# A change to a kernel

A Trainium2 kernel in raw Bass. Each change is traced through the code before it is run; then its result is given, and at the end why.

## The inputs

The reference program's inputs, by name, type and shape:

~~~text
dense_ctx: float32 [512, 16]
ids: int32 [512, 39]
tbl_0: float32 [12500, 32]
tbl_1: float32 [12500, 32]
tbl_2: float32 [12500, 32]
tbl_3: float32 [1250, 32]
tbl_4: float32 [1000, 32]
tbl_5: float32 [12500, 32]
tbl_6: float32 [12500, 32]
tbl_7: float32 [125000, 32]
tbl_8: float32 [1250, 32]
tbl_9: float32 [1250, 32]
tbl_10: float32 [1250, 32]
tbl_11: float32 [125000, 32]
tbl_12: float32 [12500, 32]
tbl_13: float32 [12500, 32]
tbl_14: float32 [12500, 32]
tbl_15: float32 [125000, 32]
tbl_16: float32 [1250, 32]
tbl_17: float32 [125000, 32]
tbl_18: float32 [1000, 32]
tbl_19: float32 [125000, 32]
tbl_20: float32 [1000, 32]
tbl_21: float32 [1250, 32]
tbl_22: float32 [12500, 32]
tbl_23: float32 [1250, 32]
tbl_24: float32 [1250, 32]
tbl_25: float32 [125000, 32]
tbl_26: float32 [1250, 32]
tbl_27: float32 [12500, 32]
tbl_28: float32 [1000, 32]
tbl_29: float32 [12500, 32]
tbl_30: float32 [1250, 32]
tbl_31: float32 [1000, 32]
tbl_32: float32 [12500, 32]
tbl_33: float32 [12500, 32]
tbl_34: float32 [1250, 32]
tbl_35: float32 [12500, 32]
tbl_36: float32 [1000, 32]
tbl_37: float32 [1250, 32]
tbl_38: float32 [12500, 32]
W_top1: float32 [416, 512]
b_top1: float32 [512]
W_top2: float32 [512, 256]
b_top2: float32 [256]
W_top3: float32 [256, 1]
L0_rec_W0: float32 [1521, 200]
L0_rec_W1: float32 [3900, 200]
L0_rec_W2: float32 [3900, 200]
L0_rec_b0: float32 [200]
L0_rec_b1: float32 [200]
L0_rec_b2: float32 [200]
~~~

## The kernel

This version passes the check below.

~~~python
B, F, D, DENSE = 512, 39, 32, 16
P = 128
UNITS, HALF = 200, 100
CHUNKS = B // P
DB = 2
COLS = DB * P
BLOCKS = CHUNKS * D // DB
MG, NGRP = 5, 25
KT = MG * NGRP
J = (F + MG - 1) // MG
G = HALF // NGRP
KLAST = (F - MG * (J - 1)) * NGRP
SHIFTS = (F + 1) // 2
SPT = 3
K0 = SPT * F
T0 = (SHIFTS + SPT - 1) // SPT
K0LAST = (SHIFTS - SPT * (T0 - 1)) * F
PARTS = 3 * F + 1
TG = 4
QA = J * G // TG
QB = (T0 + TG - 1) // TG
OFFSETS = 2 * QA + QB
TILES = T0 + 2 * J * G
ZF_SLOTS, ZH_SLOTS, ZL_SLOTS = 3, 4, 3
SUB_D = 8
SUB_BLOCKS = SUB_D // DB
SUBS = D // SUB_D
SUM_A_AT, SUM_B_AT, SUM_C_AT = 12, 14, 4
HE_LEAD = 3
ZL_LAG = 2
XT_COPY_AT, A3_COPY_AT, XB_COPY_AT = 5, 6, 12
HR_LEAD = 5
TENSOR_FILLS = {0: ("T",), 1: ("A3",), 2: (0,), 3: (1,), 4: (2,), 5: (3,),
                8: ("X0",), 9: ("X1",), 10: ("X2",), 11: ("X3",)}
POOL_LOW = {0, 2, 4, 6, 7, 9, 11, 13, 15, 17}
def offset_of(kind, q):
    return {"A": 0, "B": QA, "C": QA + QB}[kind] + q
def kind_at(o):
    if o < QA:
        return "A", o
    if o < QA + QB:
        return "B", o - QA
    return "C", o - QA - QB
def exists(kind, i):
    return {"A": 0 <= i <= BLOCKS - 1, "B": -1 <= i <= BLOCKS - 2, "C": 1 <= i <= BLOCKS}[kind]
def build_counts():
    z, low_pool, low_dve, hr, order = {}, {}, {}, {}, []
    for i in range(-1, BLOCKS + 1):
        for o in range(OFFSETS):
            kind, q = kind_at(o)
            if not exists(kind, i):
                continue
            z[kind, i, q] = len(z) + 1
            if o in POOL_LOW:
                low_pool[kind, i, q] = len(low_pool) + 1
            else:
                low_dve[kind, i, q] = len(low_dve) + 1
            if kind != "B" and q % 2 == 0:
                hr[kind, i, q // 2] = len(hr) + 1
                order.append((kind, i, q // 2))
    return z, low_pool, low_dve, hr, order
def build(nc, ids, tables, w0_direct, w0_swapped, w1, w2, sel_in, identity_in, w_top1, w_top1_dense,
          b_top1, w_top2, b_top2, w_top3, dense_t, out):
    import concourse.bass as bass
    from concourse import mybir
    from contextlib import ExitStack
    f32, f32r = mybir.dt.float32, mybir.dt.float32r
    bf16, i32 = mybir.dt.bfloat16, mybir.dt.int32
    ALU, ACT = mybir.AluOpType, mybir.ActivationFunctionType
    Z, LOWP, LOWD, HRN, HR_ORDER = build_counts()
    N_GRANULES = len(Z)
    POOL_SET = set(LOWP)
    class Step:
        def __init__(self, rep, expr=None):
            self.rep, self.expr = rep, expr
        def has(self, kind, di=0):
            return exists(kind, self.rep + di)
        def count(self, f):
            if self.expr is None:
                return f(self.rep)
            slope = (f(self.rep + 6) - f(self.rep)) // 6
            return self.expr * slope + (f(self.rep) - slope * self.rep)
    def run_steps(engine, step, first, unroll, last=BLOCKS + 1):
        for i in range(-1, first):
            step(Step(i))
        assert (BLOCKS - 1 - first) % unroll == 0
        with engine.Fori(0, (BLOCKS - 1 - first) // unroll) as turn:
            for k in range(unroll):
                step(Step(first + k, turn * unroll + (first + k)))
        for i in range(BLOCKS - 1, last + 1):
            step(Step(i))
    with ExitStack() as ctx:
        def sb(name, shape, dt=f32):
            return ctx.enter_context(nc.sbuf_tensor(name, shape, dt))
        def sem(name):
            return ctx.enter_context(nc.semaphore(name))
        weights = sb("weights", [P, TILES, 2 * UNITS], f32r)
        xb = sb("x_repeated", [P, 3, J, COLS])
        zf = sb("z_full", [P, ZF_SLOTS, TG, COLS])
        zh = sb("z_high", [P, ZH_SLOTS, TG, COLS], f32r)
        zl = sb("z_low", [P, ZL_SLOTS, TG, COLS], f32r)
        a3 = sb("x_three_times", [P, COLS])
        sel = sb("selection", [P, J + 1 + T0, KT], bf16)
        xt3 = sb("x_parts_transposed", [P, COLS], bf16)
        px = sb("x_parts", [P, 2, DB * PARTS], bf16)
        sum_a = sb("sum_a", [P, 2, DB, UNITS])
        sum_bc = sb("sum_bc", [P, DB, UNITS])
        he = sb("hidden_repeated", [P, 2, DB, KT])
        pooled = sb("pooled", [P, CHUNKS, 2 * UNITS])
        ident = sb("ident", [P, P])
        identb = sb("identb", [P, P], bf16)
        xg = sb("x_gathered", [P, F, D])
        p3 = sb("x_split", [P, SUB_BLOCKS, DB * PARTS], bf16)
        idx = sb("idx", [P, CHUNKS, F], i32)
        parts_dram = nc.dram_tensor("x_parts_dram", [BLOCKS, P, DB * PARTS], bf16, kind="Internal").ap()
        acc = [ctx.enter_context(nc.psum_tensor(f"acc{s}", [P, DB, 512], f32)) for s in range(2)]
        hr_ps = ctx.enter_context(nc.psum_tensor("hr_ps", [P, 2, 512], f32))
        sel_ps = ctx.enter_context(nc.psum_tensor("sel_ps", [P, 2, 512], f32))
        xb_flat = xb[:, :, :, :].rearrange("p a j c -> p (a j c)")
        zf_flat = zf[:, :, :, :].rearrange("p a j c -> p (a j c)")
        GW = J * UNITS
        stage = [xb_flat[:, s * GW:(s + 1) * GW].rearrange("p (t o) -> p t o", o=UNITS) for s in range(3)]
        stage.append(zf_flat[:, 0:GW].rearrange("p (t o) -> p t o", o=UNITS))
        w1t = xb_flat[0:HALF, 0:4 * 512].rearrange("p (k n) -> p k n", k=4)
        w2t = xb_flat[:, 2048:3072].rearrange("p (k n) -> p k n", k=4)
        w3t = xb_flat[:, 3072:3074]
        b1t = xb_flat[:, 3074:3078]
        b2t = xb_flat[:, 3078:3080]
        ht = xb_flat[0:HALF, 3080:5128].rearrange("p (k n) -> p k n", k=4)
        h2 = xb_flat[:, 3080:4104].rearrange("p (k n) -> p k n", k=2)
        h1 = zf_flat[:, 0:2048].rearrange("p (k n) -> p k n", k=4)
        denset = zf_flat[0:DENSE, 2048:2560]
        w1d = zf_flat[0:DENSE, 2560:3072]
        y_row = xb_flat[0:1, 5200:5712]
        const_loaded = sem("const_loaded")
        ids_loaded = sem("ids_loaded")
        stage_loaded = [sem(f"stage_loaded{s}") for s in range(4)]
        w_added = sem("w_added")
        w_high = sem("w_high")
        w_low = sem("w_low")
        identb_ready = sem("identb_ready")
        filled = sem("filled")
        pooled_zero = sem("pooled_zero")
        gathered = sem("gathered")
        split_step = sem("split_step")
        parts_stored = sem("parts_stored")
        px_loaded = [sem(f"px_loaded{s}") for s in range(2)]
        sel_done = sem("sel_done")
        sel_copied = sem("sel_copied")
        bt_half = sem("bt_half")
        he_done = sem("he_done")
        hr_done = sem("hr_done")
        z_done = sem("z_done")
        zh_done = sem("zh_done")
        low_pool = sem("low_pool")
        low_dve = sem("low_dve")
        pe_used = sem("pe_used")
        lo_copied = {k: sem(f"lo_copied_{k}") for k in "ABC"}
        sum_done = {k: sem(f"sum_done_{k}") for k in "ABC"}
        pooled_step = sem("pooled_step")
        pooled_done = {k: sem(f"pooled_done_{k}") for k in "ABC"}
        top_loaded = sem("top_loaded")
        top_t = sem("top_t")
        top_copied = sem("top_copied")
        top_mm = sem("top_mm")
        top_act = sem("top_act")
        out_stored = sem("out_stored")
        ended = {"A": lambda i: i + 1, "B": lambda i: i + 2, "C": lambda i: i}
        def phase_set(kind, i):
            return (3 * i + {"A": 1, "B": 2, "C": 3}[kind]) % 2
        def tiles_of(kind, q):
            if kind == "B":
                return [(t - TG * q, t, K0 + 1 if t == 0 else (K0LAST if t == T0 - 1 else K0),
                         K0LAST if t == T0 - 1 else K0) for t in range(TG * q, min(T0, TG * q + TG))]
            base = T0 + (J * G if kind == "C" else 0)
            rows = []
            for u in range(TG):
                j = TG * (q % 2) + u
                k = KLAST if j == J - 1 else KT
                rows.append((u, base + J * (q // 2) + j, KT + 1 if (q, j) == (0, 0) else k, k))
            return rows
        def before(kind, di, q):
            o = offset_of(kind, q) + OFFSETS * di - ZL_LAG
            k, r = kind_at(o % OFFSETS)
            return k, o // OFFSETS, r
        block = ctx.enter_context(nc.Block())
        @block.sync
        def _(sp):
            sp.dma_start(idx[:, :, :], ids).then_inc(ids_loaded, 16)
            sp.dma_start(stage[0][0:K0 + 1, 0:T0, :], w0_direct).then_inc(stage_loaded[0], 16)
            sp.dma_start(stage[1][0:K0 + 1, 0:T0, :], w0_swapped).then_inc(stage_loaded[1], 16)
            sp.dma_start(sel[0:PARTS, :, :], sel_in).then_inc(const_loaded, 16)
            sp.dma_start(ident[:, :], identity_in).then_inc(const_loaded, 16)
            for n in range(2 * G):
                s = (n + 2) % 4
                if n >= 2:
                    sp.wait_ge(w_high, max(1, n - 2))
                    sp.wait_ge(w_low, max(1, n - 2))
                src = (w1, w2)[n // G]
                g = n % G
                sp.dma_start(stage[s][0:KT + 1, 0:J, :], src[:, J * g:J * (g + 1), :]).then_inc(stage_loaded[s], 16)
            def load_parts(i, k):
                sp.dma_start(px[:, k % 2, :], parts_dram[bass.ds(i, 1), :, :].rearrange("k b n -> b (k n)")
                             ).then_inc(px_loaded[k % 2], 16)
            for k in range(4):
                if k == 0:
                    sp.wait_ge(parts_stored, 16)
                if k >= 2:
                    sp.wait_ge(sel_done, 10 * (k - 2) + 1)
                load_parts(k, k)
            with sp.Fori(1, BLOCKS // 4) as turn:
                sp.wait_ge(parts_stored, turn * 16 + 16)
                for k in range(4):
                    sp.wait_ge(sel_done, turn * 40 + (10 * (k - 2) + 1))
                    load_parts(turn * 4 + k, k)
            sp.wait_ge(z_done, N_GRANULES)
            sp.wait_ge(zh_done, N_GRANULES)
            sp.wait_ge(low_pool, len(LOWP))
            sp.wait_ge(low_dve, len(LOWD))
            for dst, src in ((w1t, w_top1), (w1d, w_top1_dense), (denset, dense_t), (b1t, b_top1), (w2t, w_top2),
                             (b2t, b_top2), (w3t, w_top3)):
                sp.dma_start(dst, src).then_inc(top_loaded, 16)
            sp.wait_ge(top_act, 7)
            sp.dma_start(out.rearrange("b o -> o b"), y_row).then_inc(out_stored, 16)
            sp.wait_ge(out_stored, 16)
        @block.gpsimd
        def _(pool):
            chain = [0]
            def link(ins):
                chain[0] += 1
                ins.then_inc(split_step, 1)
                pool.wait_ge(split_step, chain[0])
            def gather(c, fields):
                for f in fields:
                    pool.indirect_dma_start(xg[:, f, :], None, tables[f],
                                            bass.IndirectOffsetOnAxis(idx[:, c, f:f + 1], 0)).then_inc(gathered, 16)
            def split(c, s):
                n = c * SUBS + s
                if n:
                    pool.wait_ge(parts_stored, 16 * n)
                x = xg[:, :, SUB_D * s:SUB_D * (s + 1)]
                parts = p3[:, :, :].rearrange("p k (e n) -> p (k e) n", e=DB)
                for part in range(3):
                    y = parts[:, :, F * part:F * (part + 1)].rearrange("p d f -> p f d")
                    link(pool.tensor_copy(y, x))
                    if part < 2:
                        link(pool.tensor_tensor(x, x, y, ALU.subtract))
                pool.dma_start(parts_dram[n * SUB_BLOCKS:(n + 1) * SUB_BLOCKS, :, :].rearrange("k b n -> b k n"),
                               p3[:, :, :]).then_inc(parts_stored, 16)
            pool.wait_ge(ids_loaded, 16)
            gather(0, range(F))
            link(pool.memset(p3[:, :, :], 1.0))
            pool.wait_ge(gathered, 16 * F)
            for s in range(SUBS):
                split(0, s)
            def low_part(st, kind, di, q):
                z = lambda i: Z[kind, i + di, q]
                slot_of = Z[kind, st.rep + di, q] - 1
                pool.wait_ge(zh_done, st.count(z))
                if Z[kind, st.rep + di, q] > ZL_SLOTS:
                    pool.wait_ge(pe_used, st.count(lambda i: z(i) - ZL_SLOTS))
                n = len(tiles_of(kind, q))
                pool.tensor_tensor(zl[0:KT, slot_of % ZL_SLOTS, 0:n, :], zf[0:KT, slot_of % ZF_SLOTS, 0:n, :],
                                   zh[0:KT, slot_of % ZH_SLOTS, 0:n, :].bitcast(f32),
                                   ALU.subtract).then_inc(low_pool, 1)
            def step(st):
                for o in range(OFFSETS):
                    kind, q = kind_at(o)
                    lk, ldi, lq = before(kind, 0, q)
                    if st.has(lk, ldi) and (lk, st.rep + ldi, lq) in POOL_SET:
                        low_part(st, lk, ldi, lq)
                if st.expr is None and 0 <= st.rep < 5 * (CHUNKS - 1):
                    c, part = st.rep // 5 + 1, st.rep % 5
                    if part < 3:
                        if part == 0:
                            pool.wait_ge(split_step, chain[0])
                        gather(c, range(13 * part, 13 * part + 13))
                    else:
                        pool.wait_ge(gathered, 16 * F * (c + 1))
                        split(c, 2 * (part - 3))
                        split(c, 2 * (part - 3) + 1)
            run_steps(pool, step, 15, 2)
            pool.wait_ge(parts_stored, 16 * CHUNKS * SUBS)
        @block.scalar
        def _(act):
            act.wait_ge(const_loaded, 32)
            act.activation(identb[:, :], ident[:, :], ACT.Copy).then_inc(identb_ready, 1)
            act.wait_ge(w_added, 1)
            act.activation(weights[0:K0 + 1, 0:T0, 0:UNITS], stage[0][0:K0 + 1, 0:T0, :], ACT.Copy).then_inc(w_high, 1)
            for n in range(2 * G):
                s = (n + 2) % 4
                act.wait_ge(stage_loaded[s], 16 * (1 + (n + 2) // 4))
                act.activation(weights[0:KT + 1, T0 + J * n:T0 + J * (n + 1), 0:UNITS], stage[s][0:KT + 1, :, :],
                               ACT.Copy).then_inc(w_high, 1)
            act.wait_ge(w_low, 1 + 2 * G)
            act.wait_ge(filled, 1)
            def high_part(st, kind, q):
                z = lambda i: Z[kind, i, q]
                n0 = Z[kind, st.rep, q]
                act.wait_ge(z_done, st.count(z))
                if n0 > ZH_SLOTS:
                    act.wait_ge(pe_used, st.count(lambda i: z(i) - ZH_SLOTS))
                n = len(tiles_of(kind, q))
                act.activation(zh[0:KT, (n0 - 1) % ZH_SLOTS, 0:n, :], zf[0:KT, (n0 - 1) % ZF_SLOTS, 0:n, :],
                               ACT.Copy).then_inc(zh_done, 1)
            def copy_small(st, kind, di):
                if not st.has(kind, di):
                    return
                i = st.rep + di
                act.wait_ge(pe_used, st.count(lambda i: Z[kind, i + di, (QB if kind == "B" else QA) - 1]))
                if kind == "A":
                    dst = sum_a[:, i % 2, :, :]
                    if i >= 2:
                        act.wait_ge(pooled_done["A"], st.count(lambda i: ended["A"](i + di - 2)))
                        act.wait_ge(he_done, st.count(lambda i: HRN["C", i + di - 1, G - 1]))
                elif kind == "B":
                    dst = sum_bc[:, :, :]
                    if i >= 2:
                        act.wait_ge(pooled_done["C"], st.count(lambda i: ended["C"](i + di - 1)))
                    elif i >= 0:
                        act.wait_ge(pooled_done["B"], ended["B"](i - 1))
                        act.wait_ge(he_done, HRN["A", i, G - 1])
                else:
                    dst = sum_bc[:, :, :]
                    act.wait_ge(pooled_done["B"], st.count(lambda i: min(ended["B"](i + di), BLOCKS)))
                    if exists("A", i + 1):
                        act.wait_ge(he_done, st.count(lambda i: HRN["A", i + di + 1, G - 1]))
                act.activation(dst, acc[phase_set(kind, i)][:, :, UNITS:2 * UNITS], ACT.Copy).then_inc(lo_copied[kind], 1)
            def repeat_hidden(st, kind, di, g):
                if not st.has(kind, di):
                    return
                i = st.rep + di
                n0 = HRN[kind, i, g]
                if kind == "A":
                    act.wait_ge(sum_done["B"], st.count(lambda i: ended["B"](i + di - 1)))
                    v = sum_bc[:, :, NGRP * g:NGRP * (g + 1)]
                else:
                    act.wait_ge(sum_done["A"], st.count(lambda i: ended["A"](i + di - 1)))
                    v = sum_a[:, (i - 1) % 2, :, NGRP * g:NGRP * (g + 1)]
                if n0 > 2:
                    act.wait_ge(hr_done, st.count(lambda i: HRN[kind, i + di, g] - 2))
                act.activation(he[:, g % 2, :, :].rearrange("p e (r n) -> p e r n", r=MG),
                               v.unsqueeze(2).to_broadcast([P, DB, MG, NGRP]), ACT.Relu).then_inc(he_done, 1)
            def copy_parts(st):
                if st.has("B"):
                    act.wait_ge(sel_done, st.count(lambda i: 10 * (i + 1) + 1))
                    act.activation(xt3[0:PARTS, :], sel_ps[0:PARTS, 0, 0:COLS // 2].bitcast(bf16),
                                   ACT.Copy).then_inc(sel_copied, 1)
            def copy_a3(st):
                if st.has("B"):
                    act.wait_ge(sel_done, st.count(lambda i: 10 * (i + 1) + 2))
                    if st.rep >= 0:
                        act.wait_ge(z_done, st.count(lambda i: Z["B", i - 1, QB - 1]))
                    act.activation(a3[0:KT, :], sel_ps[0:KT, 1, 0:COLS], ACT.Copy).then_inc(sel_copied, 1)
            def copy_xb(st, k):
                if st.has("B"):
                    b = st.rep + 1
                    act.wait_ge(sel_done, st.count(lambda i: 10 * (i + 1) + 7 + k))
                    if b >= 3:
                        act.wait_ge(z_done, st.count(lambda i: Z["C", i - 1, QA - 1]))
                    act.activation(xb[0:KT, b % 3, 2 * k:2 * k + 2, :].rearrange("p j c -> p (j c)"),
                                   sel_ps[0:KT, k % 2, :], ACT.Copy).then_inc(sel_copied, 1)
            def step(st):
                for o in range(OFFSETS):
                    if o == SUM_C_AT:
                        copy_small(st, "C", -1)
                    if o == SUM_A_AT:
                        copy_small(st, "A", 0)
                    if o == SUM_B_AT:
                        copy_small(st, "B", 0)
                    if o == XT_COPY_AT:
                        copy_parts(st)
                    if o == A3_COPY_AT:
                        copy_a3(st)
                    if XB_COPY_AT <= o < XB_COPY_AT + 4:
                        copy_xb(st, o - XB_COPY_AT)
                    for kind, di in (("A", 0), ("C", 0), ("A", 1)):
                        for g in range(G):
                            if offset_of(kind, 2 * g) + OFFSETS * di - HE_LEAD == o:
                                repeat_hidden(st, kind, di, g)
                    kind, q = kind_at(o)
                    if st.has(kind):
                        high_part(st, kind, q)
            run_steps(act, step, 3, 6)
            for k in range(4):
                act.wait_ge(top_t, k + 1)
                if k == 0:
                    act.wait_ge(z_done, N_GRANULES)
                src = (hr_ps, sel_ps)[k // 2][0:HALF, k % 2, :]
                act.activation(ht[:, k, :], src, ACT.Copy).then_inc(top_copied, 1)
            act.wait_ge(top_loaded, 7 * 16)
            act.wait_ge(low_pool, len(LOWP))
            act.wait_ge(low_dve, len(LOWD))
            for m in range(4):
                act.wait_ge(top_mm, m + 1)
                act.activation(h1[:, m, :], acc[m // 2][:, m % 2, :], ACT.Relu, bias=b1t[:, m:m + 1]).then_inc(top_act, 1)
            for m in range(2):
                act.wait_ge(top_mm, 5 + m)
                act.activation(h2[:, m, :], hr_ps[:, m, :], ACT.Relu, bias=b2t[:, m:m + 1]).then_inc(top_act, 1)
            act.wait_ge(top_mm, 7)
            act.activation(y_row, sel_ps[0:1, 0, :], ACT.Copy).then_inc(top_act, 1)
        @block.vector
        def _(dve):
            dve.memset(zh[:, :, :, :].bitcast(f32), 1.0).then_inc(filled, 1)
            dve.memset(pooled[:, :, :], 0.0).then_inc(pooled_zero, 1)
            dve.wait_ge(stage_loaded[0], 16)
            dve.wait_ge(stage_loaded[1], 16)
            s0, s1 = stage[0][0:K0 + 1, 0:T0, :], stage[1][0:K0 + 1, 0:T0, :]
            dve.tensor_tensor(s0, s0, s1, ALU.add).then_inc(w_added, 1)
            dve.wait_ge(w_high, 1)
            dve.tensor_tensor(weights[0:K0 + 1, 0:T0, UNITS:2 * UNITS], s0,
                              weights[0:K0 + 1, 0:T0, 0:UNITS].bitcast(f32), ALU.subtract).then_inc(w_low, 1)
            for n in range(2 * G):
                w = weights[0:KT + 1, T0 + J * n:T0 + J * (n + 1), :]
                dve.wait_ge(w_high, n + 2)
                dve.tensor_tensor(w[:, :, UNITS:2 * UNITS], stage[(n + 2) % 4][0:KT + 1, :, :],
                                  w[:, :, 0:UNITS].bitcast(f32), ALU.subtract).then_inc(w_low, 1)
            dve.wait_ge(pooled_zero, 1)
            pooled_steps = [0]
            def product(st, kind, q):
                z = lambda i: Z[kind, i, q]
                n0 = Z[kind, st.rep, q]
                slot = (n0 - 1) % ZF_SLOTS
                if n0 > ZF_SLOTS:
                    was = [key for key, value in Z.items() if value == n0 - ZF_SLOTS][0]
                    wk, wi, wq = was
                    di = wi - st.rep
                    if was in POOL_SET:
                        dve.wait_ge(low_pool, st.count(lambda i: LOWP[wk, i + di, wq]))
                    else:
                        dve.wait_ge(low_dve, st.count(lambda i: LOWD[wk, i + di, wq]))
                if kind == "B":
                    for h in range(2):
                        fill = 2 * q + h
                        n = min(2, T0 - 2 * fill)
                        dve.wait_ge(sel_done, st.count(lambda i: 10 * (i + 1) + 3 + fill))
                        if fill == 0:
                            dve.wait_ge(sel_copied, st.count(lambda i: 6 * (i + 1) + 2))
                        ins = dve.tensor_tensor(
                            zf[0:KT, slot, 2 * h:2 * h + n, :],
                            a3[0:KT, :].unsqueeze(1).to_broadcast([KT, n, COLS]),
                            sel_ps[0:KT, fill % 2, 0:n * COLS].rearrange("p (t c) -> p t c", t=n), ALU.mult)
                        ins.then_inc((bt_half, z_done)[h], 1)
                    return
                b = st.rep if kind == "A" else st.rep - 1
                if q == 0 and kind == "A":
                    dve.wait_ge(sel_copied, st.count(lambda i: 6 * i + 6))
                if q % 2 == 0:
                    dve.wait_ge(hr_done, st.count(lambda i: HRN[kind, i, q // 2]))
                j0 = TG * (q % 2)
                dve.tensor_tensor(zf[0:KT, slot, :, :], xb[0:KT, b % 3, j0:j0 + TG, :],
                                  hr_ps[0:KT, (q // 2) % 2, 0:COLS].unsqueeze(1).to_broadcast([KT, TG, COLS]),
                                  ALU.mult).then_inc(z_done, 1)
            def low_part(st, kind, di, q):
                z = lambda i: Z[kind, i + di, q]
                n0 = Z[kind, st.rep + di, q]
                dve.wait_ge(zh_done, st.count(z))
                if n0 > ZL_SLOTS:
                    dve.wait_ge(pe_used, st.count(lambda i: z(i) - ZL_SLOTS))
                n = len(tiles_of(kind, q))
                dve.tensor_tensor(zl[0:KT, (n0 - 1) % ZL_SLOTS, 0:n, :], zf[0:KT, (n0 - 1) % ZF_SLOTS, 0:n, :],
                                  zh[0:KT, (n0 - 1) % ZH_SLOTS, 0:n, :].bitcast(f32),
                                  ALU.subtract).then_inc(low_dve, 1)
            def add_and_pool(st, kind, di):
                if not st.has(kind, di):
                    return
                i = st.rep + di
                dst = sum_a[:, i % 2, :, :] if kind == "A" else sum_bc[:, :, :]
                dve.wait_ge(lo_copied[kind], st.count(lambda i: ended[kind](i + di)))
                dve.tensor_tensor(dst, acc[phase_set(kind, i)][:, :, 0:UNITS], dst, ALU.add).then_inc(sum_done[kind], 1)
                first = 0 if kind == "C" else HALF
                units = UNITS - first
                at = {"B": 0, "A": HALF, "C": 2 * HALF}[kind]
                db = {"A": 0, "B": 1, "C": -1}[kind] + di
                if st.expr is None:
                    c = (st.rep + db) // (BLOCKS // CHUNKS)
                    total = pooled[:, c, at:at + units]
                else:
                    c = (st.expr + db) // (BLOCKS // CHUNKS)
                    total = pooled[:, bass.ds(c, 1), at:at + units].rearrange("p c n -> p (c n)")
                dve.wait_ge(sum_done[kind], st.count(lambda i: ended[kind](i + di)))
                dve.scalar_tensor_tensor(total, dst[:, 0, first:UNITS], 0.0, total, ALU.max, ALU.add
                                         ).then_inc(pooled_step, 1)
                dve.wait_ge(pooled_step, st.count(lambda i: steps_before(i + di, kind) + 1))
                dve.scalar_tensor_tensor(total, dst[:, 1, first:UNITS], 0.0, total, ALU.max, ALU.add
                                         ).then_inc(pooled_done[kind], 1)
            def steps_before(i, kind):
                order = []
                for s in range(-1, BLOCKS + 2):
                    for k, di, o in (("C", -1, SUM_C_AT), ("A", 0, SUM_A_AT), ("B", 0, SUM_B_AT)):
                        if exists(k, s + di):
                            order.append((k, s + di))
                return order.index((kind, i))
            def step(st):
                for o in range(OFFSETS):
                    if o == SUM_C_AT:
                        add_and_pool(st, "C", -1)
                    if o == SUM_A_AT:
                        add_and_pool(st, "A", 0)
                    if o == SUM_B_AT:
                        add_and_pool(st, "B", 0)
                    kind, q = kind_at(o)
                    lk, ldi, lq = before(kind, 0, q)
                    if st.has(lk, ldi) and (lk, st.rep + ldi, lq) not in POOL_SET:
                        low_part(st, lk, ldi, lq)
                    if st.has(kind):
                        product(st, kind, q)
            run_steps(dve, step, 3, 6)
        @block.tensor
        def _(pe):
            pe.wait_ge(identb_ready, 1)
            pe.wait_ge(w_low, 1 + 2 * G)
            def hidden_fill(st, kind, di, g):
                if not st.has(kind, di):
                    return
                n0 = HRN[kind, st.rep + di, g]
                pe.wait_ge(he_done, st.count(lambda i: HRN[kind, i + di, g]))
                if n0 > 2:
                    wk, wi, wg = HR_ORDER[n0 - 3]
                    wdi = wi - st.rep
                    pe.wait_ge(z_done, st.count(lambda i: Z[wk, i + wdi, 2 * wg + 1]))
                for e in range(DB):
                    last = pe.matmul(hr_ps[0:KT, g % 2, e * P:(e + 1) * P], he[:, g % 2, e, :], ident[:, :],
                                     start=True, stop=True, is_transpose=True)
                last.then_inc(hr_done, 1)
            def select(bank, half, which):
                return pe.matmul(sel_ps[0:KT, bank, half * COLS:(half + 1) * COLS], sel[0:PARTS, which, :],
                                 xt3[0:PARTS, :], start=True, stop=True)
            def tensor_fill(st, what):
                if not st.has("B"):
                    return
                b = st.rep + 1
                if what == "T":
                    pe.wait_ge(px_loaded[b % 2], st.count(lambda i: 16 * ((i + 1) // 2 + 1)))
                    if b >= 1:
                        pe.wait_ge(sel_copied, st.count(lambda i: 6 * i + 5))
                    for e in range(DB):
                        last = pe.transpose(sel_ps[0:PARTS, 0, e * P // 2:(e + 1) * P // 2].bitcast(bf16),
                                            px[:, b % 2, e * PARTS:(e + 1) * PARTS], identb[:, :])
                    last.then_inc(sel_done, 1)
                    return
                if what == "A3":
                    pe.wait_ge(sel_copied, st.count(lambda i: 6 * (i + 1) + 1))
                    select(1, 0, J).then_inc(sel_done, 1)
                    return
                if what in (0, 1, 2, 3):
                    if what == 1:
                        pe.wait_ge(sel_copied, st.count(lambda i: 6 * (i + 1) + 2))
                    if what == 2:
                        pe.wait_ge(bt_half, st.count(lambda i: 2 * (i + 1) + 1))
                    if what == 3:
                        pe.wait_ge(z_done, st.count(lambda i: Z["B", i, 0]))
                    for h in range(min(2, T0 - 2 * what)):
                        last = select(what % 2, h, J + 1 + 2 * what + h)
                    last.then_inc(sel_done, 1)
                    return
                k = int(what[1])
                if k == 0:
                    pe.wait_ge(bt_half, st.count(lambda i: 2 * (i + 1) + 2))
                elif k == 1:
                    pe.wait_ge(z_done, st.count(lambda i: Z["B", i, 1]))
                else:
                    pe.wait_ge(sel_copied, st.count(lambda i: 6 * (i + 1) + 1 + k))
                for h in range(2):
                    last = select(k % 2, h, 2 * k + h)
                last.then_inc(sel_done, 1)
            def granule(st, kind, q):
                i = st.rep
                if q == 0:
                    if kind == "A":
                        pe.wait_ge(sum_done["B"], st.count(lambda i: ended["B"](i - 1)))
                    elif kind == "B" and i >= 2:
                        pe.wait_ge(sum_done["C"], st.count(lambda i: ended["C"](i - 1)))
                    elif kind == "B" and i == 1:
                        pe.wait_ge(sum_done["A"], 1)
                    elif kind == "C" and i < BLOCKS:
                        pe.wait_ge(sum_done["A"], st.count(ended["A"]))
                    elif kind == "C":
                        pe.wait_ge(sum_done["C"], BLOCKS - 2)
                z = lambda i: Z[kind, i, q]
                n0 = Z[kind, i, q] - 1
                key = (kind, i, q)
                pe.wait_ge(zh_done, st.count(z))
                if key in POOL_SET:
                    pe.wait_ge(low_pool, st.count(lambda i: LOWP[kind, i, q]))
                else:
                    pe.wait_ge(low_dve, st.count(lambda i: LOWD[kind, i, q]))
                phase = acc[phase_set(kind, i)]
                last_q = q == (QB if kind == "B" else QA) - 1
                tiles = tiles_of(kind, q)
                for e in range(DB):
                    for u, w, k_high, k_low in tiles:
                        high = zh[0:k_high, n0 % ZH_SLOTS, u, e * P:(e + 1) * P]
                        low = zl[0:k_low, n0 % ZL_SLOTS, u, e * P:(e + 1) * P]
                        pe.matmul(phase[:, e, 0:2 * UNITS], high, weights[0:k_high, w, :],
                                  start=(q == 0 and u == 0), stop=False)
                        last = pe.matmul(phase[:, e, UNITS:2 * UNITS], low, weights[0:k_low, w, 0:UNITS],
                                         start=False, stop=(last_q and u == len(tiles) - 1))
                last.then_inc(pe_used, 1)
            def step(st):
                for o in range(OFFSETS):
                    for kind, di in (("A", 0), ("C", 0), ("A", 1)):
                        for g in range(G):
                            if offset_of(kind, 2 * g) + OFFSETS * di - HR_LEAD == o:
                                hidden_fill(st, kind, di, g)
                    for what in TENSOR_FILLS.get(o, ()):
                        tensor_fill(st, what)
                    kind, q = kind_at(o)
                    if st.has(kind):
                        granule(st, kind, q)
            run_steps(pe, step, 3, 2)
            for kind in "ABC":
                pe.wait_ge(pooled_done[kind], BLOCKS)
            for k in range(4):
                dst = (hr_ps, sel_ps)[k // 2]
                for c in range(CHUNKS):
                    last = pe.matmul(dst[0:HALF, k % 2, c * P:(c + 1) * P], pooled[:, c, k * HALF:(k + 1) * HALF],
                                     ident[:, :], start=True, stop=True, is_transpose=True)
                last.then_inc(top_t, 1)
            pe.wait_ge(top_loaded, 7 * 16)
            pe.wait_ge(top_copied, 4)
            for m in range(4):
                dst = acc[m // 2][:, m % 2, :]
                for k in range(4):
                    pe.matmul(dst, w1t[:, k, m * P:(m + 1) * P], ht[:, k, :], start=(k == 0), stop=False)
                pe.matmul(dst, w1d[:, m * P:(m + 1) * P], denset, start=False, stop=True).then_inc(top_mm, 1)
            pe.wait_ge(top_act, 4)
            for m in range(2):
                for k in range(4):
                    last = pe.matmul(hr_ps[:, m, :], w2t[:, k, m * P:(m + 1) * P], h1[:, k, :], start=(k == 0),
                                     stop=(k == 3))
                last.then_inc(top_mm, 1)
            pe.wait_ge(top_act, 6)
            for k in range(2):
                last = pe.matmul(sel_ps[0:1, 0, :], w3t[:, k:k + 1], h2[:, k, :], start=(k == 0), stop=(k == 1))
            last.then_inc(top_mm, 1)
def selection():
    import numpy as np
    s = np.zeros((PARTS, J + 1 + T0, KT), np.float32)
    for part in range(3):
        for j in range(J):
            for p in range(KT):
                m = MG * j + p // NGRP
                if m < F:
                    s[F * part + m, j, p] = 1
        for p in range(K0):
            s[F * part + p % F, J, p] = 1
            for t in range(T0):
                shift = SPT * t + p // F
                if shift < SHIFTS:
                    s[F * part + (p % F + shift) % F, J + 1 + t, p] = 1
    s[PARTS - 1, J, K0] = 1
    s[PARTS - 1, J + 1, K0] = 1
    return s
def kernel(**inputs):
    import ml_dtypes
    import numpy as np
    import concourse.bacc as bacc
    from concourse import mybir
    from concourse.bass_utils import run_bass_kernel_spmd
    a = {k: np.ascontiguousarray(v) for k, v in inputs.items()}
    zero = np.zeros((1, UNITS), np.float32)
    rows0 = np.concatenate([a["L0_rec_W0"], a["L0_rec_b0"][None], zero])
    bias_row, zero_row = F * F, F * F + 1
    direct = np.full((K0 + 1, T0), zero_row)
    swapped = np.full((K0 + 1, T0), zero_row)
    for t in range(T0):
        for p in range(K0):
            s, m = SPT * t + p // F, p % F
            if s < SHIFTS:
                n = (m + s) % F
                direct[p, t] = m * F + n
                if s:
                    swapped[p, t] = n * F + m
    direct[K0, 0] = bias_row
    tiles = np.full((KT + 1, G * J), F * HALF + 1)
    for g in range(G):
        for j in range(J):
            for p in range(KT):
                m, n = MG * j + p // NGRP, NGRP * g + p % NGRP
                if m < F:
                    tiles[p, J * g + j] = m * HALF + n
    tiles[KT, 0] = F * HALF
    def packed(layer):
        rows = np.concatenate([a[f"L0_rec_W{layer}"], a[f"L0_rec_b{layer}"][None], zero])
        return rows[tiles]
    arrays = {
        "ids": np.ascontiguousarray(a["ids"].reshape(CHUNKS, P, F).transpose(1, 0, 2)),
        "w0_direct": rows0[direct], "w0_swapped": rows0[swapped],
        "w1": packed(1), "w2": packed(2),
        "sel": selection().astype(ml_dtypes.bfloat16),
        "identity": np.eye(P, dtype=np.float32),
        "w_top1": np.ascontiguousarray(a["W_top1"][:4 * HALF].reshape(4, HALF, 512).transpose(1, 0, 2)),
        "w_top1_dense": a["W_top1"][4 * HALF:],
        "b_top1": np.ascontiguousarray(a["b_top1"].reshape(4, P).T),
        "w_top2": np.ascontiguousarray(a["W_top2"].reshape(4, P, 256).transpose(1, 0, 2)),
        "b_top2": np.ascontiguousarray(a["b_top2"].reshape(2, P).T),
        "w_top3": np.ascontiguousarray(a["W_top3"].reshape(2, P).T),
        "dense_t": np.ascontiguousarray(a["dense_ctx"].T),
    }
    for f in range(F):
        arrays[f"tbl_{f}"] = a[f"tbl_{f}"]
    nc = bacc.Bacc("TRN2", target_bir_lowering=False, num_devices=1)
    dram = {name: nc.dram_tensor(name, v.shape, mybir.dt.from_np(v.dtype), kind="ExternalInput").ap()
            for name, v in arrays.items()}
    out = nc.dram_tensor("y", (B, 1), mybir.dt.float32, kind="ExternalOutput").ap()
    build(nc, dram["ids"], [dram[f"tbl_{f}"] for f in range(F)], dram["w0_direct"], dram["w0_swapped"], dram["w1"],
          dram["w2"], dram["sel"], dram["identity"], dram["w_top1"], dram["w_top1_dense"], dram["b_top1"],
          dram["w_top2"], dram["b_top2"], dram["w_top3"], dram["dense_t"], out)
    result = run_bass_kernel_spmd(nc, [arrays], core_ids=[0])
    return result.results[0]["y"]
~~~

## The check

Each version is built for the chip and then run in the instruction-level simulator with its race detector on. The run must end, and the outputs must be finite and agree with the reference within bounds. A version can fail by a data race, a semaphore race, a deadlock, NaN or inf, wrong values, a read of memory that it has not written, or a refusal by the build. The simulator fills memory that was never written with NaN and refuses most reads of bytes that still belong to an earlier tile.

## Change 1, to the kernel above

~~~diff
--- before.py
+++ after.py
@@ -28,10 +28,10 @@
 SUM_A_AT, SUM_B_AT, SUM_C_AT = 12, 14, 4
 HE_LEAD = 3
 ZL_LAG = 2
-XT_COPY_AT, A3_COPY_AT, XB_COPY_AT = 5, 6, 12
+XT_COPY_AT, A3_COPY_AT, XB_COPY_AT = 17, 20, 12
 HR_LEAD = 5
-TENSOR_FILLS = {0: ("T",), 1: ("A3",), 2: (0,), 3: (1,), 4: (2,), 5: (3,),
-                8: ("X0",), 9: ("X1",), 10: ("X2",), 11: ("X3",)}
+FILLS = ((12, "T", 1), (15, "A3", 1), (16, 0, 1), (0, 1, 0), (4, 2, 0), (5, 3, 0),
+         (8, "X0", 0), (9, "X1", 0), (10, "X2", 0), (11, "X3", 0))
 POOL_LOW = {0, 2, 4, 6, 7, 9, 11, 13, 15, 17}
 def offset_of(kind, q):
     return {"A": 0, "B": QA, "C": QA + QB}[kind] + q
@@ -81,7 +81,7 @@
             slope = (f(self.rep + 6) - f(self.rep)) // 6
             return self.expr * slope + (f(self.rep) - slope * self.rep)
     def run_steps(engine, step, first, unroll, last=BLOCKS + 1):
-        for i in range(-1, first):
+        for i in range(-2, first):
             step(Step(i))
         assert (BLOCKS - 1 - first) % unroll == 0
         with engine.Fori(0, (BLOCKS - 1 - first) // unroll) as turn:
@@ -341,16 +341,16 @@
                     act.wait_ge(hr_done, st.count(lambda i: HRN[kind, i + di, g] - 2))
                 act.activation(he[:, g % 2, :, :].rearrange("p e (r n) -> p e r n", r=MG),
                                v.unsqueeze(2).to_broadcast([P, DB, MG, NGRP]), ACT.Relu).then_inc(he_done, 1)
-            def copy_parts(st):
-                if st.has("B"):
-                    act.wait_ge(sel_done, st.count(lambda i: 10 * (i + 1) + 1))
+            def copy_parts(st, di):
+                if st.has("B", di):
+                    act.wait_ge(sel_done, st.count(lambda i: 10 * (i + di + 1) + 1))
                     act.activation(xt3[0:PARTS, :], sel_ps[0:PARTS, 0, 0:COLS // 2].bitcast(bf16),
                                    ACT.Copy).then_inc(sel_copied, 1)
-            def copy_a3(st):
-                if st.has("B"):
-                    act.wait_ge(sel_done, st.count(lambda i: 10 * (i + 1) + 2))
-                    if st.rep >= 0:
-                        act.wait_ge(z_done, st.count(lambda i: Z["B", i - 1, QB - 1]))
+            def copy_a3(st, di):
+                if st.has("B", di):
+                    act.wait_ge(sel_done, st.count(lambda i: 10 * (i + di + 1) + 2))
+                    if st.rep + di >= 0:
+                        act.wait_ge(z_done, st.count(lambda i: Z["B", i + di - 1, QB - 1]))
                     act.activation(a3[0:KT, :], sel_ps[0:KT, 1, 0:COLS], ACT.Copy).then_inc(sel_copied, 1)
             def copy_xb(st, k):
                 if st.has("B"):
@@ -368,10 +368,10 @@
                         copy_small(st, "A", 0)
                     if o == SUM_B_AT:
                         copy_small(st, "B", 0)
-                    if o == XT_COPY_AT:
-                        copy_parts(st)
-                    if o == A3_COPY_AT:
-                        copy_a3(st)
+                    if o == XT_COPY_AT % OFFSETS:
+                        copy_parts(st, 1 - XT_COPY_AT // OFFSETS)
+                    if o == A3_COPY_AT % OFFSETS:
+                        copy_a3(st, 1 - A3_COPY_AT // OFFSETS)
                     if XB_COPY_AT <= o < XB_COPY_AT + 4:
                         copy_xb(st, o - XB_COPY_AT)
                     for kind, di in (("A", 0), ("C", 0), ("A", 1)):
@@ -526,41 +526,41 @@
             def select(bank, half, which):
                 return pe.matmul(sel_ps[0:KT, bank, half * COLS:(half + 1) * COLS], sel[0:PARTS, which, :],
                                  xt3[0:PARTS, :], start=True, stop=True)
-            def tensor_fill(st, what):
-                if not st.has("B"):
-                    return
-                b = st.rep + 1
+            def tensor_fill(st, what, di):
+                if not st.has("B", di):
+                    return
+                b = st.rep + di + 1
                 if what == "T":
-                    pe.wait_ge(px_loaded[b % 2], st.count(lambda i: 16 * ((i + 1) // 2 + 1)))
+                    pe.wait_ge(px_loaded[b % 2], st.count(lambda i: 16 * ((i + di + 1) // 2 + 1)))
                     if b >= 1:
-                        pe.wait_ge(sel_copied, st.count(lambda i: 6 * i + 5))
+                        pe.wait_ge(sel_copied, st.count(lambda i: 6 * (i + di) + 5))
                     for e in range(DB):
                         last = pe.transpose(sel_ps[0:PARTS, 0, e * P // 2:(e + 1) * P // 2].bitcast(bf16),
                                             px[:, b % 2, e * PARTS:(e + 1) * PARTS], identb[:, :])
                     last.then_inc(sel_done, 1)
                     return
                 if what == "A3":
-                    pe.wait_ge(sel_copied, st.count(lambda i: 6 * (i + 1) + 1))
+                    pe.wait_ge(sel_copied, st.count(lambda i: 6 * (i + di + 1) + 1))
                     select(1, 0, J).then_inc(sel_done, 1)
                     return
                 if what in (0, 1, 2, 3):
                     if what == 1:
-                        pe.wait_ge(sel_copied, st.count(lambda i: 6 * (i + 1) + 2))
+                        pe.wait_ge(sel_copied, st.count(lambda i: 6 * (i + di + 1) + 2))
                     if what == 2:
-                        pe.wait_ge(bt_half, st.count(lambda i: 2 * (i + 1) + 1))
+                        pe.wait_ge(bt_half, st.count(lambda i: 2 * (i + di + 1) + 1))
                     if what == 3:
-                        pe.wait_ge(z_done, st.count(lambda i: Z["B", i, 0]))
+                        pe.wait_ge(z_done, st.count(lambda i: Z["B", i + di, 0]))
                     for h in range(min(2, T0 - 2 * what)):
                         last = select(what % 2, h, J + 1 + 2 * what + h)
                     last.then_inc(sel_done, 1)
                     return
                 k = int(what[1])
                 if k == 0:
-                    pe.wait_ge(bt_half, st.count(lambda i: 2 * (i + 1) + 2))
+                    pe.wait_ge(bt_half, st.count(lambda i: 2 * (i + di + 1) + 2))
                 elif k == 1:
-                    pe.wait_ge(z_done, st.count(lambda i: Z["B", i, 1]))
+                    pe.wait_ge(z_done, st.count(lambda i: Z["B", i + di, 1]))
                 else:
-                    pe.wait_ge(sel_copied, st.count(lambda i: 6 * (i + 1) + 1 + k))
+                    pe.wait_ge(sel_copied, st.count(lambda i: 6 * (i + di + 1) + 1 + k))
                 for h in range(2):
                     last = select(k % 2, h, 2 * k + h)
                 last.then_inc(sel_done, 1)
@@ -603,8 +603,9 @@
                         for g in range(G):
                             if offset_of(kind, 2 * g) + OFFSETS * di - HR_LEAD == o:
                                 hidden_fill(st, kind, di, g)
-                    for what in TENSOR_FILLS.get(o, ()):
-                        tensor_fill(st, what)
+                    for at, what, di in FILLS:
+                        if at == o:
+                            tensor_fill(st, what, di)
                     kind, q = kind_at(o)
                     if st.has(kind):
                         granule(st, kind, q)
~~~

### Trace

1. The hunks in order.
 - Constants: `XT_COPY_AT, A3_COPY_AT` become 17 and 20. `TENSOR_FILLS` becomes `FILLS`, triples of offset, fill and step shift.
 - `run_steps`: every engine using it starts at step -2.
 - Scalar copies: `copy_parts` and `copy_a3` take `di`, touching `xt3`, `a3`, `sel_ps`, `sel_done`, `sel_copied`.
 - Scalar dispatch: `% OFFSETS` and `1 - AT // OFFSETS`.
 - `tensor_fill`: takes `di`; touches `px_loaded`, `sel_copied`, `bt_half`, `z_done`, `sel_ps` banks 0 and 1.
 - Tensor dispatch: loops over `FILLS`.

2. Constants. J = 8, T0 = 7, KT = 125, QA = 8, QB = 2, OFFSETS = 18, BLOCKS = 64. A takes offsets 0-7, B 8-9, C 10-17. `exists("B", i)` holds for -1 to 62. `copy_parts` runs at offset 17 with di = 1, `copy_a3` at 20 % 18 = 2 with di = 0.

3. Order of the counts. The tensor engine in step i issues fills 1, 2, 3 of B(i) at 0, 4, 5, X0-X3 at 8-11, then T, A3 and fill 0 of B(i+1) at 12, 15, 16. Ten `sel_done` increments per block keep their old order. ScalarE copies a3 at 2, xb0-xb3 at 12-15, then xt of B(i+1) at 17, so the six `sel_copied` numbers also keep their meaning.

4. First step, -2. Does anything run that should not? A, C and B at di = 0 do not exist; `("A", 1)` gives A(-1), absent. Only T, A3 and fill 0 of B(-1) run, with b = 0 and `px_loaded[0]` >= 16*(0//2+1) = 16, which the first load meets. `identb` and weight preparation are waited for before the steps, and `pool` tests `0 <= st.rep` before gathering. This start is sound.

5. T at offset 12, step i. Bank 0 last held X2. The wait `6 * (i + di) + 5` at di = 1 is 6(i+1)+5, the xb2 copy of B(i), made by ScalarE at offset 14. Can ScalarE get there while the tensor engine stands before granule 12? Its high parts 12 and 13 need `pe_used` for granules 8 and 9, already done. Its B copy at 14 needs granule 9. VectorE products 12 and 13 need lows 9 and 10 and hidden fills issued at 5 and 7. Yes, it gets there.

6. A3 at offset 15 waits for the xt copy at ScalarE's offset 17. High parts 15 and 16 need granules 11 and 12; `repeat_hidden` for A(i+1) g = 0 needs `sum_done["B"]`, made at VectorE's offset 14. The copy itself needs T, issued at 12. `hidden_fill` for A(i+1) g = 1, also at 15, needs ScalarE's offset 17, where `copy_parts` comes before `repeat_hidden`. No cycle. Bank 1 held X3; the xt count lies beyond xb3's, so X3 has been read. The old `xt3` readers, the last of them X0-X3, precede T on the tensor queue, and the Trainium skill states that matmuls complete in program order, so the `sel_done` wait covers overwriting `xt3`.

7. Fill 1 at offset 0 waits for `6 * (i + di + 1) + 2`, the a3 copy at ScalarE's offset 2. High parts 0 and 1 need granules 14 and 15 of the previous step, done; products A q0 and q1 need hidden fill g0 from offset 13. `copy_a3` waits for the previous B products before overwriting `a3`. Fill 2 at 4 still waits for VectorE's first B half at 8; that half needs fill 0 and low 5, which needs only granule 2. A middle step therefore goes round.

8. Parts supply. T now needs block i+2. The last gathered chunk starts at block 48, and Pool finishes its splits in step 14, far ahead. SP loads px(k) after T(k-2). This holds in the middle.

9. The end of the loop. `run_steps` makes `step(Step(first + k, turn * unroll + (first + k)))`, and `has` tests `self.rep + di`, the first trip's step, not the running one. For the tensor engine first = 3, unroll = 2: (64-1-3)/2 = 30 turns, steps 3 to 3+2*29+1 = 62. Is the B(i+1) work valid in every trip? With rep = 4, `exists("B", 5)` is true, so the body contains T, A3 and fill 0 unconditionally. At i = 62 they are for B(63), which `i <= BLOCKS - 2` excludes. The old di = 0 stayed valid up to 62; the shift exceeds it by one.

10. The value waited for there. b = 6 for rep 4, so the semaphore is `px_loaded[0]`. The count at rep is 16*((4+2)//2+1) = 64; at rep + 6 it is 16*(12//2+1) = 112; slope 8. At i = 62: 64 + 8*58 = 528. SP loads `range(4)` and then `Fori(1, BLOCKS // 4)`, 15 turns of four, 64 blocks in all. The even ones give `px_loaded[0]` 32*16 = 512. No other line increments it, so 528 never comes.

11. Consequence. In step 62 at offset 12 the tensor engine stops before granule 12. ScalarE's loop, first = 3, unroll = 6, also ends at 62; its `copy_parts` there would wait for `sel_done` 10*64+1 = 641, while 64 blocks give 640. Once granules stop, `pe_used` stalls the others, and SP's wait for `N_GRANULES` never passes. `pe` never reaches the post-loop steps, where `has` would have excluded B(63).

12. Other places. `A` at di = 1 reaches A(63), which exists, so only the new B shift overruns. Slopes of the new waits are linear over six steps: `sel_done` 60/6, `sel_copied` 36/6, `bt_half` 12/6. No new operand shape or engine appears, and tensor bytes are unchanged.

13. Weighing. Banks, `xt3` and `a3` are ordered through the first and middle trips, so no earlier race shows. The certain fault is the wait for 528 against a maximum of 512 in the last rolled trip, on every schedule. The forecast is a hang.

Verdict before the run: it deadlocks (chance of passing: 3 in 100).

### Result

The version deadlocked.

~~~text
DeadlockException: Deadlock detected!
simulate(): machine quiescent with 7 timeline(s) still parked — deadlock:
  The program has branches, so an instruction said to be still to come may never run.
  Core 0: PE is stuck at I-6551 (RegisterAlu, just before kernel.py:538): px_loaded0 (Sem115) is 512 and must be >= 528. Everything found on this core that adds to it has run; SP I-125 (DMACopy, kernel.py:203) is the last in program order.
  Core 0: SP is stuck at I-140 (EventSemaphore, just before kernel.py:222): z_done (Sem122) is 1128 and must be >= 1152. DVE I-4545 (TensorTensor, kernel.py:451) would add 1, but comes 3 instructions after I-4540, where DVE is stuck; 23 more instructions would add to it.
  Core 0: DVE is stuck at I-4540 (EventSemaphore, just before kernel.py:461): zh_done (Sem123) is 1126 and must be >= 1127. ACT I-1777 (Activation, kernel.py:304) adds 1 on each pass of its loop, and ACT is stuck in that loop at I-2874; 131 more instructions would add to it.
  Core 0: ACT is stuck at I-2874 (Activation, kernel.py:304): pe_used (Sem126) is 1122 and must be >= 1123. PE I-5772 (Matmult, kernel.py:597) adds 1 on each pass of its loop, and PE is stuck in that loop at I-6551; 59 more instructions would add to it.
  Core 0: PL is stuck at I-1404 (TensorTensor, kernel.py:263): pe_used (Sem126) is 1122 and must be >= 1123. PE I-5772 (Matmult, kernel.py:597) adds 1 on each pass of its loop, and PE is stuck in that loop at I-6551; 59 more instructions would add to it.
~~~

## Trying a fix

Steps 9 to 11 found this: PE's px_loaded0 at 512, needing 528, is step 10's arithmetic in step 62; the other four lines follow. The repair must take step 62 out of the rolled trips on PE and ACT alike, so `run_steps` is the place.

~~~diff
--- before.py
+++ after.py
@@ -85,8 +85,8 @@
             step(Step(i))
         assert (BLOCKS - 1 - first) % unroll == 0
-        with engine.Fori(0, (BLOCKS - 1 - first) // unroll) as turn:
+        with engine.Fori(0, (BLOCKS - 1 - first) // unroll - 1) as turn:
             for k in range(unroll):
                 step(Step(first + k, turn * unroll + (first + k)))
-        for i in range(BLOCKS - 1, last + 1):
+        for i in range(BLOCKS - 1 - unroll, last + 1):
             step(Step(i))
     with ExitStack() as ctx:
~~~

PE rolls steps 3 to 60 and ACT 3 to 56; the rest are written out, so `has("B", 1)` sees 62 itself and drops B(63) on both engines. Ten `sel_done` increments for each of 64 blocks then match every wait. The written-out steps use the same formulas at concrete steps. The remaining risk is a second fault in the tail, which the hang hid; the early fills leave nothing waiting there, so passing is likely. Chance of passing: 92 in 100.

The patched version passed the check.

The run confirms that the change passes the check once step 62 is emitted outside the loop. It says nothing of a chip, on which the patched version was not run. The patch cures the fault and keeps every early fill. It gives up one rolled turn on each engine that uses `run_steps`, VectorE and Pool included, so more steps are written out. Its two lines belong together, and neither was tested alone. No other printed place needs mending.

## Why change 1 failed

The rule comes from the code: `return exists(kind, self.rep + di)` decides at emission for the first trip's step, so whatever it admits must exist in every trip that the body serves. Before the change the fills belonged to B(i), and B(62) exists, so the rolled waits were safe.

A chip would hang too (not run): no increment takes `px_loaded[0]` past 512, and the Trainium skill's page on debugging hangs lists unsatisfiable semaphore waits.

The trace in hindsight. The forecast of a hang was right. Steps 9 and 10 decided it, and recounted they hold, as does 641 against 640 in step 11; the message shows ScalarE stopping at the high part of offset 16 (`pe_used` 1123), before reaching that copy. One slip: step 4 says "Only T, A3 and fill 0 of B(-1) run", but ScalarE's `copy_parts` also runs in step -2, with di = 1, and A3 waits for it. The first result settles that the trips before step 62 do not deadlock; the patched version keeps the new bank and `xt3` order and passes in the simulator.

To carry over. When work in a rolled loop is moved to a neighbouring step and its existence is tested only at emission, test the existence bound at the last trip as well as the first, and compare the wait there with the total of all increments.
